# A change to a kernel

A Trainium2 kernel in raw Bass. Each change is traced through the code before it is run; then its result is given, and at the end why.

## The kernel

This version passes the check below. Parts that the changes do not touch are left out, as marked.

~~~python
from contextlib import ExitStack
import numpy as np
import concourse.bass as bass
from concourse import mybir
F = mybir.dt.float32
BF = mybir.dt.bfloat16
I32 = mybir.dt.int32
U32 = mybir.dt.uint32
ALU = mybir.AluOpType
ACT = mybir.ActivationFunctionType
AX = mybir.AxisListType.X
PE_ENGINE = mybir.EngineType.PE
DVE_ENGINE = mybir.EngineType.DVE
N = 3125
NB = 25
# ... lines 16 to 22 left out
class Sem:
    def __init__(self, sem, step, first=0):
        self.sem, self.step, self.first = sem, step, first
        self.n = self.base = 0
    def up(self):
        self.n += 1
        return self.step
    def at(self, k):
        assert k > 0
        return self.first + (self.base + k) * self.step
    def now(self):
        return self.first + self.n * self.step
class Ring:
    def __init__(self, nc, name, size):
        self.slots = [Sem(nc.alloc_semaphore(f"{name}{i}"), 16) for i in range(size)]
    def sem(self, t):
        return self.slots[t % len(self.slots)].sem
    def up(self, t):
        return self.slots[t % len(self.slots)].up()
    def at(self, t):
        s = self.slots[t % len(self.slots)]
        return s.at(t // len(self.slots) + 1)
class Kernel:
    def __init__(self, nc):
        self.nc = nc
        self.sems, self.rings, self.names = {}, {}, 0
# ... lines 49 to 55 stand in the diff
                old = min(self.idle, key=Sem.now)
                self.idle.remove(old)
                self.sems[name] = Sem(old.sem, step, old.now())
            else:
                self.sems[name] = Sem(self.nc.alloc_semaphore(name), step)
            if lasting:
                self.lasting.add(name)
        return self.sems[name]
    def ring(self, name, size):
# ... lines 65 to 67 left out
    def begin(self):
        self.idle += [s for name, s in self.sems.items() if name not in self.lasting]
        self.sems = {name: s for name, s in self.sems.items() if name in self.lasting}
        for s in self.sems.values():
            s.base = s.n
        for r in self.rings.values():
            for s in r.slots:
                s.base = s.n
# ... lines 76 to 78 left out
    def alloc(self, es):
        def sb(n, shape, dt=F):
            return es.enter_context(self.nc.sbuf_tensor(self.nm(n), shape, dt))
        return sb
    def dram(self, name, shape, dt=F):
        return self.nc.dram_tensor(name, shape, dt).ap()
def fence(k):
    nc, met = k.nc, k.sem("fence_met", lasting=True)
    nc.vector.drain().then_inc(met.sem, met.up())
    nc.scalar.drain().then_inc(met.sem, met.up())
    nc.tensor.drain().then_inc(met.sem, met.up())
    nc.sync.drain().then_inc(met.sem, met.up())
    nc.vector.wait_ge(met.sem, met.now())
    nc.scalar.wait_ge(met.sem, met.now())
    nc.tensor.wait_ge(met.sem, met.now())
    nc.sync.wait_ge(met.sem, met.now())
    nc.gpsimd.wait_ge(met.sem, met.now())
def chain(k, op, *args, **kw):
    done = k.sem("vector_step", lasting=True)
    k.nc.vector.wait_ge(done.sem, done.now())
    return op(*args, **kw).then_inc(done.sem, done.up())
def step(k, ins):
    done = k.sem("vector_step", lasting=True)
    return ins.then_inc(done.sem, done.up())
def after_steps(k, engine):
    done = k.sem("vector_step", lasting=True)
    engine.wait_ge(done.sem, done.now())
def bc(ap, shape):
    return ap.to_broadcast(shape)
# ... lines 108 to 111 left out
def mm(k, out, lhsT, rhs, start=True, stop=True):
    return k.nc.tensor.matmul(out, lhsT, rhs, start=start, stop=stop, skip_group_check=True)
def gather(k, out, table, index, rows):
    return k.nc.gpsimd.indirect_dma_start(
        out=out, out_offset=None, in_=table, in_offset=bass.IndirectOffsetOnAxis(ap=index, axis=0),
# ... lines 117 to 120 left out
class Offsets:
    def __init__(self, k, engine, offs, top):
        self.k, self.engine, self.offs, self.top = k, engine, offs, top
        self.at = None
    def __call__(self, t):
        if self.at != t // 8:
            self.at = t // 8
            n = min(8, self.offs.shape[1] - 8 * self.at)
            _, self.regs = self.k.nc.values_load_multi_w_load_instructions(
                self.offs[0:1, 8 * self.at:8 * self.at + n], engines=[self.engine], min_val=0, max_val=self.top,
                skip_runtime_bounds_check_because="a tile's block is at most 24 by construction")
        return self.regs[t % 8]
# ... lines 133 to 141 left out
    k.iof = al("iof", [128, 128], F)
# ... lines 143 to 145 left out
    k.tiles = al("tiles", [128, 576], F)
# ... lines 147 to 164 left out
        vec = nc.vector
# ... lines 166 to 178 left out
        self.name, self.T, self.bits, self.half = name, T, bits, 64.0 * E
# ... lines 180 to 183 left out
        self.st = al(f"st_{name}", [128, 26])
        self.dl = al(f"dl_{name}", [128, T])
        self.src = al(f"src_{name}", [128, T], U32)
        self.blk = al(f"blk_{name}", [128, self.C])
        self.blk128 = al(f"blk128_{name}", [128, self.C])
        self.window = al(f"window_{name}", [128, self.C], U32)
def int_parts(t, src):
# ... lines 191 to 194 left out
    if len(src.shape) == 1:
        part = lambda a, b, n: (t[a:b, 0:n], src[a * c:a * c + (b - a) * n].rearrange("(p c) -> p c", c=n))
    else:
        part = lambda a, b, n: (t[a:b, 0:n, :].rearrange("p a b -> p (a b)"),
                                src[a * c:a * c + (b - a) * n, :].rearrange("(p c) w -> p (c w)", c=n))
    parts = [part(0, even, c)]
# ... lines 201 to 207 left out
        sb = k.alloc(es)
        self.first = sb("keys", [128, 1, 512])
# ... lines 210 to 216 left out
        self.last = sb("last", [1, 3, 128], I32)
# ... lines 218 to 223 left out
        self.blk = [g.blk for g in graphs]
        self.blk128 = [g.blk128 for g in graphs]
        self.window = [g.window for g in graphs]
def make_keys(k, e, a, x, wl):
    nc = k.nc
    vec, act, sp = nc.vector, nc.scalar, nc.sync
    J = 416
    ei = a['L1_ffn_edge_index']
    with ExitStack() as es:
        sb = k.alloc(es)
# ... lines 234 to 236 left out
        at = sb("at", [128, J, 3])
        far, whole, low = sb("far", [128, 512]), sb("whole", [128, 512], I32), sb("low", [128, 512], I32)
        head = sb("head", [128, 512], I32)
        first = sb("first", [128, 3])
        cleared, loaded = k.sem("edges_cleared"), k.sem("edges_loaded", 16)
# ... lines 242 to 244 left out
        parts = [q for t, name in zip(cols, ('dst', 'src', 'edge_type_8')) for q in int_parts(t, a[name])]
        parts_at = int_parts(at, a['edge_attr_3'])
        kA, kB, kn = (t.bitcast(I32) for t in (e.first[:, 0, :], e.later[:, 0, :], e.later[:, 1, :]))
        def sync():
            sp.wait_ge(cleared.sem, cleared.at(5))
            for to, of in parts:
                sp.dma_start(to, of).then_inc(loaded.sem, loaded.up())
            for t, row in zip(cols_n, (1, 0)):
                sp.dma_start(t[:, :], ei[row, :].rearrange("(p c) -> p c", c=512)).then_inc(loaded_n.sem, loaded_n.up())
            for to, of in parts_at:
                sp.dma_start(to, of).then_inc(loaded_at.sem, loaded_at.up())
# ... lines 256 to 264 left out
        def scalar():
            act.wait_ge(loaded_at.sem, loaded_at.at(len(parts_at)))
            act.copy(e.rows[:, :, 1:4], at[:, :, :]).then_inc(put.sem, put.up())
# ... lines 268 to 273 left out
        def joined(key, bits):
# ... lines 275 to 284 left out
        def vector():
            for t, fill in zip(cols, (4095, 0, 0)):
                vec.memset(t[:, :], fill).then_inc(cleared.sem, cleared.up())
            vec.memset(at[:, :, :], 0.0).then_inc(cleared.sem, cleared.up())
            vec.memset(x[:, 24 * D:], 0.0).then_inc(cleared.sem, cleared.up())
# ... lines 290 to 297 left out
            vec.wait_ge(loaded.sem, loaded.at(len(parts)))
# ... lines 299 to 316 left out
def onehots8(k, out, places, t):
    halves = places[:, t:t + 8].rearrange("p (a b) -> p a b", a=2)
    return k.nc.vector.tensor_tensor(out.rearrange("p n (a b) -> p n a b", a=2),
                                     bc(k.io4[:, :, :].unsqueeze(2), [128, 128, 2, 4]),
                                     bc(halves.unsqueeze(1), [128, 128, 2, 4]), ALU.is_equal)
# ... lines 322 to 340 left out
        k, vec = self.k, self.k.nc.vector
# ... lines 342 to 358 left out
        k, vec = self.k, self.k.nc.vector
# ... lines 360 to 386 left out
        k, vec = self.k, self.k.nc.vector
        ii, bit, sign, turn = self.ii, self.bit, self.sign, self.turn
        at = 0
# ... lines 390 to 411 left out
        at = 1 - at
# ... lines 413 to 432 left out
        self.at = at
class FirstTable:
    def __init__(self, k, es, x, h, xT, wl, table):
        sb = k.alloc(es)
# ... lines 437 to 440 left out
        self.sums, self.squares = sb("sums", [128, NB]), sb("squares", [128, NB])
# ... lines 442 to 444 left out
    def begin(self):
        k = self.k
        self.summed, self.meant, self.squared = k.sem("row_sums"), k.sem("row_means"), k.sem("row_squares")
        self.least_set, self.rooted, self.scaled = k.sem("least_set"), k.sem("row_roots"), k.sem("row_scales")
        self.normed, self.turned, self.kept = k.sem("rows_normed"), k.sem("turned"), k.sem("turn_kept")
        self.projected, self.taken = k.sem("projected"), k.sem("projected_kept")
        self.stored = k.ring("table_stored", 6)
    def small(self):
        self.k.nc.vector.memset(self.least[:, :], 1e-5).then_inc(self.least_set.sem, self.least_set.up())
    def spreads(self):
        act = self.k.nc.scalar
        act.wait_ge(self.k.nodes_loaded.sem, self.k.nodes_loaded.now())
        for b in range(NB):
            if b >= 2:
                act.wait_ge(self.summed.sem, self.summed.at(b - 1))
            act.activation(self.junk[:, b % 2, :], self.x3[:, b, :], ACT.Identity,
                           accum_out=self.sums[:, b:b + 1]).then_inc(self.summed.sem, self.summed.up())
        act.wait_ge(self.summed.sem, self.summed.at(NB))
# ... lines 463 to 475 left out
        k, vec = self.k, self.k.nc.vector
# ... lines 477 to 481 left out
    def scalar(self):
        act, k = self.k.nc.scalar, self.k
        act.wait_ge(self.scaled.sem, self.scaled.at(1))
        P = len(self.pairs)
# ... lines 486 to 503 left out
    def tensor(self):
        pe, k = self.k.nc.tensor, self.k
        P = len(self.pairs)
# ... lines 507 to 537 left out
def sort_keys(k, e, m, n, rows):
    nc = k.nc
    vec, act, pe = nc.vector, nc.scalar, nc.tensor
    with ExitStack() as es:
        sb = k.alloc(es)
# ... lines 543 to 548 left out
        begin, count = sb("begin", [128, 26]), sb("count", [128, 25])
        tile, window, above = sb("tile", [128, 5]), sb("window", [128, 5]), sb("above", [128, 5, 24])
        zeros = sb("zeros", [128, PAIRS // 128])
        signed, summed = k.sem("blocks_signed"), k.sem("signs_summed")
# ... lines 553 to 585 left out
        def tiles_of(g, j):
            S, st, C = e.starts[:, 26 * j:26 * j + 26], g.st, g.C
# ... lines 588 to 632 left out
def store_tiles(k, dram, g, rows, stored):
    sp = k.nc.sync
    whole, rest = 128 * 128 * (g.C - 1), g.T - 128 * (g.C - 1)
# ... lines 636 to 640 left out
    vec, C = k.nc.vector, g.C
# ... lines 642 to 644 left out
        ins = vec.tensor_scalar(dl[:, c, :], hi[:, c, :], g.blk128[:, c:c + 1], None, ALU.subtract)
# ... lines 646 to 650 left out
    chain(k, vec.scalar_tensor_tensor, out=flags[:, :, :], in0=hi[:, 0:C, :], scalar=-FILL, in1=match[:, 0:C, :],
          op0=ALU.add, op1=ALU.mult)
    after_steps(k, vec)
    vec.tensor_scalar(flags[:, :, :], flags[:, :, :], FILL, None, ALU.add).then_inc(flagged.sem, flagged.up())
def place_keys(k, e, m):
    nc = k.nc
    vec, act, pe, gp, sp = nc.vector, nc.scalar, nc.tensor, nc.gpsimd, nc.sync
    C = m.C
    with ExitStack() as es:
        sb = k.alloc(es)
# ... lines 661 to 664 left out
        dlb = sb("dlb", [128, C, 128], BF)
# ... lines 666 to 714 left out
class LaterLists:
# ... lines 716 to 718 left out
        sb = k.alloc(es)
# ... lines 720 to 730 left out
        self.dlb = sb("dlb", [128, n.C, 128], BF)
# ... lines 732 to 735 left out
    def joined(self):
# ... lines 737 to 741 left out
        self.turned, self.kept = k.sem("lists_turned"), k.sem("lists_kept")
# ... lines 743 to 747 left out
        for g, keys, of in ((self.n, self.keys_n, 2), (self.m, self.keys_m, 1)):
# ... lines 749 to 754 left out
        for g, of in ((1, 2), (0, 1)):
# ... lines 756 to 780 left out
        k, vec, low = self.k, self.k.nc.vector, self.low
# ... lines 782 to 801 left out
    def tensor(self, i):
# ... lines 803 to 806 left out
        if 0 <= u < 3:
            of = (self.dl, self.src, self.ids)[u]
# ... lines 809 to 814 left out
def gather_attrs(k, n=None):
    gp, ring, cast = k.nc.gpsimd, k.attr_ring, k.attr_cast
# ... lines 817 to 829 left out
def tile_blocks(k, T, st, blk, offsets):
    vec, pe = k.nc.vector, k.nc.tensor
    halves = [(0, min(T, 512))] + ([(512, T)] if T > 512 else [])
    with ExitStack() as es:
        sb = k.alloc(es)
        first = sb("first", [24, 24])
        col = sb("col", [24, 1])
        above = sb("above", [24, T])
        k.begin()
        compared, counted = k.sem("firsts_compared"), k.sem("blocks_counted")
        def vector():
            chain(k, vec.tensor_tensor, first[:, :], st[0:24, 1:25], k.ident[0:24, 0:24], ALU.mult)
            chain(k, vec.tensor_reduce, col[:, :], first[:, :], AX, ALU.add)
            after_steps(k, vec)
            vec.tensor_scalar(above[:, :], k.tiles[0:24, 0:T], col[:, 0:1], None,
                              ALU.is_ge).then_inc(compared.sem, compared.up())
            vec.wait_ge(counted.sem, counted.at(1))
            for h, (u, v) in enumerate(halves):
                step(k, vec.tensor_copy(blk[:, u:v], k.ps[h][:, 0:v - u]))
            after_steps(k, vec)
            for i, (w, o) in enumerate(offsets):
                vec.tensor_scalar(o, blk[32 * i:32 * i + 1, :], float(w), None, ALU.mult)
        def tensor():
            pe.wait_ge(compared.sem, compared.at(1))
            for h, (u, v) in enumerate(halves):
                ins = mm(k, k.ps[h][:, 0:v - u], k.ones[0:24, :], above[:, u:v])
            ins.then_inc(counted.sem, counted.up())
        vector()
        tensor()
        fence(k)
def both_graphs(k, a, x):
# ... lines 861 to 863 left out
    k.T, k.T2, k.first, k.second = m.T, n.T, m, n
# ... lines 865 to 882 left out
    sb = k.alloc(k.layer)
# ... lines 884 to 894 left out
    with ExitStack() as es:
        blk = k.alloc(es)("blk_m", [128, m.T])
        tile_blocks(k, m.T, m.st, blk, ((256, k.off256), (768, k.off768), (24, k.off24), (265, k.off265)))
def edge_flags_dram(k, name, T, TS):
    nc = k.nc
    d = k.dram(f"dsts_{name}", (128 * (TS + 2),))
    with ExitStack() as es:
        s = k.alloc(es)("sent", [TS - T + 1, 128])
        k.begin()
        cleared, stored = k.sem("edges_cleared"), k.sem("sentinels_stored", 16)
# ... lines 905 to 922 left out
        turned, kept, stored = k.sem("turned"), k.sem("turn_kept"), k.ring("rows_stored", 4)
# ... lines 924 to 950 left out
def seg_softmax(k, L, H, C, T, flags, M=None):
    nc = k.nc
    vec, act, pe, sp = nc.vector, nc.scalar, nc.tensor, nc.sync
    Q, J = H * C, T // C
    n = 128 * J
    weigh = M is not None and H > 1
# ... lines 957 to 960 left out
    with ExitStack() as es:
        sb = k.alloc(es)
# ... lines 963 to 968 left out
        first, last = sb("first", [128, n]), begins
# ... lines 970 to 976 left out
        turned, kept, gated = k.sem("turned"), k.sem("turn_kept"), k.sem("row_gates_made")
        scanned, ends_turned = k.sem("scanned"), k.sem("scan_ends_turned")
        joined, carried, maxima = k.sem("carries_joined"), k.sem("carries_turned"), k.sem("maxima_made")
# ... lines 980 to 983 left out
        def tiles(g):
            return slice(*spans[g])
# ... lines 986 to 1120 left out
    vec, act, pe = nc.vector, nc.scalar, nc.tensor
# ... lines 1122 to 1125 left out
        sb = k.alloc(es)
# ... lines 1127 to 1230 left out
    def begin(self):
        self.made = self.k.sem("scores_made")
# ... lines 1233 to 1260 left out
        self.k, self.sb = k, k.alloc(es)
# ... lines 1262 to 1278 left out
def project_rows(k, xT, w, M, projected, taken, at=0):
# ... lines 1280 to 1296 left out
def seg_sum(k, T, table, rows, idx, dl, offs, acc, later, meanwhile):
    nc = k.nc
    vec, pe, gp = nc.vector, nc.tensor, nc.gpsimd
    S, R = 8, 4
    G = T // S
    with ExitStack() as es:
        sb = k.alloc(es)
        k.begin()
        g = sb("g", [128, R * S, D])
        oh = sb("oh", [128, 3 * S, 128])
        off = Offsets(k, DVE_ENGINE, offs, 24 * D)
        gathered, summed = k.ring("group_gathered", 6).slots, k.sem("sums_of_group", lasting=True)
# ... lines 1309 to 1326 left out
        def mark(i):
            if i >= 3:
                vec.wait_ge(summed.sem, summed.at(i - 2))
            for t in range(S * i, S * i + S, 4):
                ins = onehots(k, oh[:, t % (3 * S):t % (3 * S) + 4, :], dl, t)
            ins.then_inc(marked.sem, marked.up())
# ... lines 1333 to 1357 left out
        marked, added = k.sem("onehots_made"), k.sem("tile_added")
# ... lines 1359 to 1365 left out
def seg_mean(k, T, table, dl, ex, out, H, kept, W=D, least=1.0e-30, M=None, own=None, x=None):
    nc = k.nc
    vec, act, pe, gp, sp = nc.vector, nc.scalar, nc.tensor, nc.gpsimd, nc.sync
    S, R, V = 4, 4, D + H * (1 if own is None else 2)
# ... lines 1370 to 1372 left out
    TS = ex.shape[1] // H
# ... lines 1374 to 1376 left out
        sb = k.alloc(es)
        k.begin()
        g = sb("g", [128, R * S, max(V1, W)])
        oh = sb("oh", [128, 3 * S, 128])
        acc = sb("acc", [128, 2, NB * 265])
# ... lines 1382 to 1384 left out
        off = Offsets(k, DVE_ENGINE, k.off265, 24 * 265)
# ... lines 1386 to 1388 left out
        marked, weighed_v, weighed_a = k.sem("onehots_made"), k.sem("rows_weighed_v"), k.sem("rows_weighed_a")
        summed, added, cleared = k.sem("group_summed"), k.sem("tile_added"), k.sem("sums_cleared")
# ... lines 1391 to 1472 left out
        def mark(engine, i, tiles, done):
            if i >= 3:
                engine.wait_ge(summed.sem, summed.at(i - 2))
            for t in range(S * i + tiles.start, S * i + tiles.stop):
                place = oh[:, t % (3 * S), :]
                if H == 1:
                    ins = engine.tensor_scalar(place, k.iof[:, :], dl[:, t:t + 1], ex[:, t:t + 1], ALU.is_equal,
                                               ALU.mult)
                else:
                    ins = engine.tensor_scalar(place, k.iof[:, :], dl[:, t:t + 1], None, ALU.is_equal)
            ins.then_inc(done.sem, done.up())
        def weigh(i):
            wait_rows(vec, i)
            t, n = S * i + on_act, S - on_act
            gv = g[:, rows_at(t, n), 0:D].rearrange("p t (h c) -> p t h c", h=H)
            vec.tensor_tensor(gv, gv, bc(av[:, t:t + n, :].unsqueeze(3), [128, n, H, D // H]),
                              ALU.mult).then_inc(weighed_v.sem, weighed_v.up())
# ... lines 1490 to 1546 left out
class DstMarks:
    def __init__(self, k, es, rows, T, done, R=3):
        sb = k.alloc(es)
        self.k, self.rows, self.T, self.done, self.R = k, rows, T, done, R
        self.rowb = sb("rowb", [128, 2, 2048], BF)
        self.oh = sb("ohT", [128, R, 512], BF)
        self.loaded, self.marked = k.ring("dst_rows_loaded", 2), k.sem("dst_marked")
# ... lines 1554 to 1563 left out
    def mark(self, i):
        vec, c = self.k.nc.vector, i // 4
        if i % 4 == 0:
            vec.wait_ge(self.loaded.sem(c), self.loaded.at(c))
        if i >= self.R:
            self.done(vec, i - self.R)
        vec.tensor_scalar(self.oh[:, i % self.R, :], self.rowb[:, c % 2, 512 * (i % 4):512 * (i % 4) + 512],
                          self.k.pidx[:, 0:1], None, ALU.is_equal).then_inc(self.marked.sem, self.marked.up())
    def of(self, t):
        return self.oh[:, (t // 4) % self.R, 128 * (t % 4):128 * (t % 4) + 128]
class PairCounts:
    def __init__(self, k, es):
        sb = k.alloc(es)
# ... lines 1577 to 1579 left out
        self.same = sb("same", [128, EDGES])
        self.last = sb("last", [128, EDGES])
        self.one = sb("one", [128, EDGES])
        self.part = sb("part", [128, EDGES], I32)
# ... lines 1584 to 1590 left out
        self.joined, self.carried = k.sem("carries_joined"), k.sem("carries_turned")
# ... lines 1592 to 1600 left out
        k, vec = self.k, self.k.nc.vector
# ... lines 1602 to 1618 left out
    def places(self):
        k, vec = self.k, self.k.nc.vector
        part, spot, at = self.part, self.spot, k.pair_at
# ... lines 1622 to 1644 left out
        k, vec = self.k, self.k.nc.vector
# ... lines 1646 to 1654 left out
        chain(k, vec.scalar_tensor_tensor, out=k.pair_count[:, :], in0=self.same[:, :], scalar=self.ends[:, 2:3],
              in1=k.pair_count[:, :], op0=ALU.mult, op1=ALU.add)
def scatter_counts(k, n):
    gp, ring, cast = k.nc.gpsimd, k.pairs_sent, k.index_cast
    S = k.pair_spot.shape[1]
# ... lines 1660 to 1668 left out
def gatv2_logits(k, T, table, xr3, Wr, wr, att_row, att, bias, brow, H, L, kept, sums, h3, own, x):
    nc = k.nc
    vec, act, pe, gp, sp = nc.vector, nc.scalar, nc.tensor, nc.gpsimd, nc.sync
    G, R = T // 4, 4 if H == 4 else 6
    with ExitStack() as es:
        sb = k.alloc(es)
# ... lines 1675 to 1678 left out
        Lv = L.rearrange("p (h t) -> p t h", h=H)
        gathered, stored = k.ring("group_gathered", 6).slots, k.ring("group_stored", 6)
        joined, scaled, relued = k.sem("rows_joined"), k.sem("rows_scaled"), k.sem("leaky_made")
        weighed, summed = k.sem("rows_weighed"), k.sem("heads_summed")
        off = Offsets(k, PE_ENGINE, k.off768, 24 * 3 * D)
# ... lines 1684 to 1816 left out
    vec, sp = nc.vector, nc.sync
    with ExitStack() as es:
        sb = k.alloc(es)
# ... lines 1820 to 1841 left out
class DstRows:
    def __init__(self, k, xT, wr, h3, xr3, rest):
        self.k, self.xT, self.wr, self.h3, self.xr3, self.rest = k, xT, wr, h3, xr3, rest
        self.loaded, self.projected, self.taken = k.sem("weights_loaded", 16), k.sem("projected"), k.sem("projected_kept")
        self.part_a, self.part_v = k.sem("parts_kept_a"), k.sem("parts_kept_v")
    def part(self, b, j):
        return self.xr3[:, 3 * D * b + D * j:3 * D * b + D * (j + 1)]
# ... lines 1849 to 1857 left out
        vec, xT = self.k.nc.vector, self.xT
# ... lines 1859 to 1877 left out
def gat_layer(k, table, kept, xT, Wr, att, bias, brow, H, acc, x=None):
    T, TS = k.T, k.TS
    with ExitStack() as es:
        sb = k.alloc(es)
        L = sb("L", [128, H * TS])
# ... lines 1883 to 1889 left out
        M = sb("M", [128, H * TS])
        seg_softmax(k, L[:, :], H, 32 if H == 4 else 112, TS, k.m_flags, M[:, :])
        seg_mean(k, T, table, k.dlA, L[:, :], acc[:, :], H, kept, M=M[:, :], own=own[:, :, :], x=x)
def turned_pairs(k, h3, made, n_made, xT, by_vector, late):
    pe, vec, act = k.nc.tensor, k.nc.vector, k.nc.scalar
# ... lines 1895 to 1897 left out
        return sum(by_vector(q) for q in range(i + 1))
# ... lines 1899 to 1914 left out
    def keep_v(i):
        if 0 <= i < len(pairs) and by_vector(i):
            vec.wait_ge(turned.sem, turned.at(i + 1))
            to, of = halves(i)
            vec.tensor_copy(to, of).then_inc(kept_v.sem, kept_v.up())
    def keep_a(i):
        if 0 <= i < len(pairs) and not by_vector(i):
            act.wait_ge(turned.sem, turned.at(i + 1))
            to, of = halves(i)
# ... lines 1924 to 1935 left out
    vec, act = nc.vector, nc.scalar
# ... lines 1937 to 1969 left out
    sb = k.alloc(k.pair_lists)
# ... lines 1971 to 1983 left out
def slice_weights(k, a, xT, xn, sw):
    nc = k.nc
    vec, act, pe, sp = nc.vector, nc.scalar, nc.tensor, nc.sync
    with ExitStack() as es:
        sb = k.alloc(es)
# ... lines 1989 to 1999 left out
        loaded, cleared = k.sem("weights_loaded", 16), k.sem("weights_cleared")
# ... lines 2001 to 2008 left out
        def sync():
# ... lines 2010 to 2014 left out
            sp.wait_ge(cleared.sem, cleared.at(1))
# ... lines 2016 to 2049 left out
        def scalar():
            for i in range(4):
                act.wait_ge(turned.sem, turned.at(i + 1))
                act.copy(wxT[:, i, :], k.ps[i][:, 0:D]).then_inc(turn_kept.sem, turn_kept.up())
# ... lines 2054 to 2059 left out
        def vector():
            vec.memset(ws[:, :], 0.0).then_inc(cleared.sem, cleared.up())
# ... lines 2062 to 2101 left out
def slice_attention(k, a, Pm, pp):
    nc = k.nc
    vec, act, pe, sp = nc.vector, nc.scalar, nc.tensor, nc.sync
    with ExitStack() as es:
        sb = k.alloc(es)
# ... lines 2107 to 2113 left out
        st = sb("st", [128, 4, D + 1])
# ... lines 2115 to 2121 left out
        at = sb("at", [64, 8, 64])
# ... lines 2123 to 2128 left out
        ready, made, kept = k.sem("heads_ready"), k.sem("heads_made"), k.sem("heads_kept")
# ... lines 2130 to 2233 left out
def slices_back(k, x, a, sw, Pm):
    nc = k.nc
    vec, act, pe = nc.vector, nc.scalar, nc.tensor
    with ExitStack() as es:
# ... lines 2238 to 2259 left out
        def apply(b):
            pe.wait_ge(kept.sem, kept.at(b + 1))
            if b == 0:
                pe.wait_ge(moved.sem, moved.now())
# ... lines 2264 to 2301 left out
def relation_tables(k, x, xT, table, later, ahead, w, wl, brow):
# ... lines 2303 to 2305 left out
    with ExitStack() as es:
# ... lines 2307 to 2314 left out
        def sync():
# ... lines 2316 to 2325 left out
            for q in stored.slots:
                sp.wait_ge(q.sem, q.now())
# ... lines 2328 to 2347 left out
        def vector():
            ahead.wait(vec)
            vec.tensor_tensor(x3, x3, bc(brow[:, :].unsqueeze(1), [128, NB, D]), ALU.add).then_inc(biased.sem,
                                                                                               biased.up())
            vec.wait_ge(later.loaded.sem, later.loaded.now())
# ... lines 2353 to 2363 left out
        def scalar():
            for i in range(1, 4 * NB, 2):
                act.wait_ge(projected.sem, projected.at(i + 1))
                wait_slot(act, i)
                act.copy(buf[:, i % 6, :], k.ps[2 + i % 4][:, :]).then_inc(kept_a.sem, kept_a.up())
# ... lines 2369 to 2373 left out
def stage_l1_gnn(k, x, a):
# ... lines 2375 to 2378 left out
    with ExitStack() as es:
# ... lines 2380 to 2398 left out
        fence(k)
# ... lines 2400 to 2423 left out
def top2_gates(k, sc, E, gates):
    vec = k.nc.vector
    with ExitStack() as es:
# ... lines 2427 to 2434 left out
        io = bc(k.iof[:, 0:E].unsqueeze(1), [128, NB, E])
        def vector():
# ... lines 2437 to 2439 left out
            chain(k, vec.tensor_tensor, gates, io, bc(mf[:, :, 0:1], [128, NB, E]), ALU.is_equal)
            chain(k, vec.tensor_tensor, gates, gates, bc(w[:, :, 0:1], [128, NB, E]), ALU.mult)
            chain(k, vec.tensor_tensor, t1[:, :, :], io, bc(mf[:, :, 1:2], [128, NB, E]), ALU.is_equal)
            chain(k, vec.tensor_tensor, t1[:, :, :], t1[:, :, :], bc(w[:, :, 1:2], [128, NB, E]), ALU.mult)
            chain(k, vec.tensor_tensor, gates, gates, t1[:, :, :], ALU.add)
        vector()
        fence(k)
def second_lists(k):
    T = k.second.T
    k.gate_lists = ExitStack()
    sb = k.alloc(k.gate_lists)
# ... lines 2451 to 2471 stand in the diff
        self.w, self.x, self.h, self.ad3, self.asr, self.adr = wg, x, h, ad3, asr, adr
        self.table, self.own = table, own
        self.tmp, self.ad = sb("tmp", [128, NB, 16]), sb("ad", [128, NB, 4])
    def begin(self):
        Scores.begin(self)
        self.rows, self.stored = self.k.sem("gate_rows_made"), self.k.sem("gate_rows_stored", 16)
    def sync(self):
        sp, wide = self.k.nc.sync, self.table.rearrange("(b p) c -> p b c", p=128)
# ... lines 2480 to 2484 left out
    def vector(self):
# ... lines 2486 to 2489 left out
        for b0, b1, of in self.places():
            step(k, vec.tensor_copy(h[:, b0:b1, 0:16], of))
        after_steps(k, vec)
        for i, (r, o) in enumerate(((self.asr, h[:, :, 16:20]), (self.adr, ad[:, :, :]))):
            if i:
                vec.wait_ge(rows.sem, rows.at(1))
            step(k, vec.tensor_tensor(tmp[:, :, :], h[:, :, 0:16], bc(r[:, :].unsqueeze(1), [128, NB, 16]), ALU.mult))
            after_steps(k, vec)
            vec.tensor_reduce(o, tmp[:, :, :].rearrange("p b (h c) -> p b h c", h=4), AX,
# ... lines 2499 to 2508 left out
def gate_logits(k, a, T, table, gs, ad3, L, xT, ys):
# ... lines 2510 to 2516 left out
    with ExitStack() as es:
# ... lines 2518 to 2531 left out
        off = Offsets(k, PE_ENGINE, k.n12, 24 * 12)
        marks = DstMarks(k, es, k.n_rows, T, lambda eng, i: eng.wait_ge(spread_done.sem, spread_done.at(i + 1)), RM)
        Lh = L.rearrange("p (h t) -> p h t", h=4)
        Lv = Lh[:, :, 0:T]
# ... lines 2536 to 2619 left out
        def spread(i):
            pe.wait_ge(marks.marked.sem, marks.marked.at(i + 1))
# ... lines 2622 to 2644 left out
        def cut_rows(i):
            act.wait_ge(gathered[i % R].sem, gathered[i % R].at(4 * (i // R + 1)))
            r = 4 * (i % R)
            act.copy(gs[:, 4 * i:4 * i + 4, 0:20], wide[:, r:r + 4, 0:20]).then_inc(cut.sem, cut.up())
# ... lines 2649 to 2663 left out
        def finish(c):
# ... lines 2665 to 2668 left out
            chain(k, vec.scalar_tensor_tensor, out=Lv[:, :, s], in0=Lv[:, :, s], scalar=0.2, in1=Lv[:, :, s],
                  op0=ALU.mult, op1=ALU.max)
        def vector():
            vec.memset(Lh[:, :, T:], 0.0)
            for i in range(RM):
                marks.mark(i)
            for n in range(steps + 1):
                for i in range(groups_by(n), groups_by(n + 1)):
                    if i + RM < G:
                        marks.mark(i + RM)
# ... lines 2679 to 2691 left out
        fence(k)
class ExpertOutputs:
    R = 10
    def __init__(self, k, es, ys):
# ... lines 2696 to 2700 left out
        self.first = [s.now() for s in self.loaded.slots]
# ... lines 2702 to 2707 left out
def add_experts(k, x, gates, outputs):
# ... lines 2709 to 2720 left out
            outputs.wait(vec, b)
            for e in range(E):
                if e >= 1:
                    vec.wait_ge(added.sem, added.at(E * b + e))
                vec.scalar_tensor_tensor(out=x3[:, b, :], in0=outputs.y[:, b % R, e, :], scalar=gates[:, b, e:e + 1],
                                         in1=x3[:, b, :], op0=ALU.mult, op1=ALU.add).then_inc(added.sem, added.up())
    sync()
    vector()
    fence(k)
# ... lines 2730 to 2793 stand in the diff
                              ALU.subtract).then_inc(rests.sem, rests.up())
        def split_second(q):
# ... lines 2796 to 2833 stand in the diff
        fence(k)
def gate_scores(k, acc, h, own, rows16, sc):
    nc = k.nc
    vec, act = nc.vector, nc.scalar
    bg, lg, lb = rows16
    with ExitStack() as es:
        sb = k.alloc(es)
        k.begin()
# ... lines 2842 to 2846 left out
        v = acc[:, :].rearrange("p (b c) -> p b c", b=NB)
# ... lines 2848 to 2850 left out
        def row16(r):
            return bc(r[:, :].unsqueeze(1), [128, NB, 16])
        def vector():
# ... lines 2854 to 2872 left out
            for s, w3 in enumerate((c3, h[:, :, 0:16])):
                w = w3.rearrange("p b (h c) -> p b h c", h=4)
                step(k, vec.tensor_tensor(w, w, bc(both[:, s, :, :].unsqueeze(3), [128, NB, 4, 4]), ALU.mult))
            chain(k, vec.tensor_tensor, c3, c3, h[:, :, 0:16], ALU.add)
            chain(k, vec.tensor_tensor, c3, c3, row16(bg), ALU.add)
            chain(k, vec.tensor_reduce, mu[:, :], c3, AX, ALU.add)
            chain(k, vec.tensor_scalar, mu[:, :], mu[:, :], 1.0 / 16, None, ALU.mult)
            chain(k, vec.tensor_tensor, c3, c3, bc(mu[:, :].unsqueeze(2), [128, NB, 16]), ALU.subtract)
            chain(k, vec.tensor_tensor, tmp[:, :, :], c3, c3, ALU.mult)
            chain(k, vec.tensor_reduce, mu[:, :], tmp[:, :, :], AX, ALU.add)
# ... lines 2883 to 2887 left out
            chain(k, vec.tensor_tensor, c3, c3, bc(mu[:, :].unsqueeze(2), [128, NB, 16]), ALU.mult)
# ... lines 2889 to 2891 left out
            chain(k, vec.tensor_reduce, sc[:, :, 0:4], c3.rearrange("p b (h e) -> p b e h", h=4), AX, ALU.add)
# ... lines 2893 to 2901 left out
def stage_l1_ffn(k, x, a):
# ... lines 2903 to 2905 left out
    with ExitStack() as es:
# ... lines 2907 to 2909 left out
        with ExitStack() as e2:
# ... lines 2911 to 2926 left out
            gs = s2("gs", [128, T, 24])
            L = s2("L", [128, 4 * k.TS2])
            gate_logits(k, a, T, table, gs, ad3, L[:, :], xT, ys)
            M = s2("M", [128, 4 * k.TS2])
            scatter_counts(k, EDGES - k.pairs_begun)
            seg_softmax(k, L[:, :], 4, 32, k.TS2, k.n_flags, M[:, :])
            acc = s2("acc", [128, NB * 24])
# ... lines 2934 to 2955 left out
def convolutions(k, x, xn, xT, dinv, ahead, w1, w2, b1, b2):
# ... lines 2957 to 2960 left out
    with ExitStack() as es:
# ... lines 2962 to 2972 left out
        summed, x_made = k.sem("block_summed"), k.sem("residual_made")
# ... lines 2974 to 2976 left out
        def sync():
            ring_done(k, sp, k.pairs_sent)
            for u in range(2 * NB):
                if u >= R:
                    sp.wait_ge(summed.sem, summed.at(u - R + 1))
# ... lines 2982 to 3010 left out
        def sums(u, tab, taken):
# ... lines 3012 to 3017 left out
            ins.then_inc(summed.sem, summed.up())
# ... lines 3019 to 3033 left out
        def scalar():
# ... lines 3035 to 3037 left out
            for b in range(NB):
# ... lines 3039 to 3046 left out
                act.copy(rowT[:, b % 2, :], k.ps[6][:, 0:D]).then_inc(kept.sem, kept.up())
                act.wait_ge(squared.sem, squared.at(b + 1))
                act.activation(nr[:, b:b + 1], nr[:, b:b + 1], ACT.Sqrt).then_inc(rooted.sem, rooted.up())
        def vector():
# ... lines 3051 to 3057 left out
            vec.tensor_tensor(x3, x3, bc(b2[:, :].unsqueeze(1), [128, NB, D]), ALU.add).then_inc(x_made.sem, x_made.up())
# ... lines 3059 to 3067 left out
            for b in range(NB):
                vec.wait_ge(summed.sem, summed.at(NB + b + 1))
# ... lines 3070 to 3076 left out
        def row_made(b):
            r = row[:, b % 2, :]
            vec.wait_ge(summed.sem, summed.at(b + 1))
# ... lines 3080 to 3132 left out
def route(k, mf, C, E, T, pos, ohE, offsets, node, spot=None):
    nc = k.nc
    vec, pe = nc.vector, nc.tensor
    with ExitStack() as es:
# ... lines 3137 to 3144 left out
        st = sb("st", [128, E])
# ... lines 3146 to 3154 left out
        tiles = sb("tiles", [128, 2, C, T], BF)
        nf = sb("nf", [128, T])
        marked, ranked = k.sem("experts_marked"), k.sem("experts_ranked")
        rows_marked, tiles_marked, found = k.sem("rows_marked"), k.sem("tiles_marked"), k.sem("nodes_found")
        parts = [slice(c0, min(c0 + 512 // E, C)) for c0 in range(0, C, 512 // E)]
        def first(i):
            return 0 if spot is None else NB * i + 1
        def tensor():
            pe.wait_ge(marked.sem, marked.at(1))
# ... lines 3164 to 3176 left out
        def vector():
# ... lines 3178 to 3182 left out
            vec.tensor_tensor(O[:, :, :], bc(k.iof[:, 0:E].unsqueeze(1), [128, C, E]),
                              bc(mf.unsqueeze(2), [128, C, E]), ALU.is_equal).then_inc(marked.sem, marked.up())
# ... lines 3185 to 3221 left out
            for i in range(C // NB):
# ... lines 3223 to 3225 left out
                vec.tensor_tensor(rows[:, :, :], bc(k.iof[:, :].unsqueeze(1), [128, NB, 128]),
                                  bc(row[:, c].unsqueeze(2), [128, NB, 128]),
                                  ALU.is_equal).then_inc(rows_marked.sem, rows_marked.up())
# ... lines 3229 to 3263 left out
class RouterRows(Scores):
# ... lines 3265 to 3268 left out
    def begin(self):
        k = self.k
        Scores.begin(self)
        self.cleared, self.biases = k.sem("weights_cleared"), k.sem("biases_loaded", 16)
    def first_vector(self):
        k, vec = self.k, self.k.nc.vector
        vec.memset(self.bf[:, :, :], 0.0).then_inc(self.cleared.sem, self.cleared.up())
        k.nc.sync.wait_ge(self.cleared.sem, self.cleared.at(1))
# ... lines 3277 to 3279 left out
    def vector(self):
        k, vec = self.k, self.k.nc.vector
        vec.wait_ge(self.biases.sem, self.biases.at(6))
        vec.wait_ge(self.cleared.sem, self.cleared.at(1))
# ... lines 3284 to 3293 left out
    def begin(self):
        RouterRows.begin(self)
        self.weights_turned, self.weights_kept = self.k.sem("weights_turned"), self.k.sem("weights_kept")
# ... lines 3297 to 3496 left out
def l3_tables(k, a, xT, h3, ad3, table, ew, ahead, w, acol, we):
# ... lines 3498 to 3500 left out
    with ExitStack() as es:
# ... lines 3502 to 3506 left out
        rest = sb("rest", [128, 4, D])
# ... lines 3508 to 3626 left out
def l3_logits(k, h3, ad3, a32, ew, table, kept, L, bias, x):
# ... lines 3628 to 3631 left out
    Lv = L.rearrange("p (h t) -> p h t", h=8)[:, :, 0:T]
    Lt = L.rearrange("p (h t) -> p t h", h=8)
    with ExitStack() as es:
# ... lines 3635 to 3645 left out
        joined, relued, weighed = k.sem("pair_spread"), k.sem("relu_made"), k.sem("relu_weighed")
        summed, collected, taken = k.sem("heads_summed"), k.sem("linear_kept"), k.sem("pair_taken")
        off = Offsets(k, PE_ENGINE, k.off768, 24 * 3 * D)
# ... lines 3649 to 3775 left out
def edge_columns(k, a, acol, we, loaded):
    sp = k.nc.sync
    k.begin()
    cleared = k.sem("weights_cleared")
# ... lines 3780 to 3787 left out
def stage_l3_gnn(k, x, a):
# ... lines 3789 to 3791 left out
    with ExitStack() as es:
        sb = k.alloc(es)
        L = sb("L", [128, 8 * k.TS])
# ... lines 3795 to 3938 left out
def add_two(k, x3, ys, weight):
    nc = k.nc
    vec, sp = nc.vector, nc.sync
    S, R = 5, 6
# ... lines 3943 to 4069 left out
~~~

## The check

Each version is built for the chip and then run in the instruction-level simulator with its race detector on. The run must end, and the outputs must be finite and agree with the reference within bounds. A version can fail by a data race, a semaphore race, a deadlock, NaN or inf, wrong values, a read of memory that it has not written, or a refusal by the build. The simulator fills memory that was never written with NaN and refuses most reads of bytes that still belong to an earlier tile.

## Change 1, to the kernel above

~~~diff
--- before.py
+++ after.py
@@ -49,7 +49,8 @@
         self.idle, self.lasting = [], set()
         self.bounds = {}
         self.edges = ExitStack()
-        self.ps = [nc.alloc_psum_tensor(f"ps{i}", [128, 512], F) for i in range(8)]
+        self.sums = nc.alloc_psum_tensor("ps", [128, 8 * 512], F)
+        self.ps = [self.sums[:, 512 * i:512 * (i + 1)] for i in range(8)]
     def sem(self, name, step=1, lasting=False):
         if name not in self.sems:
             if self.idle and not lasting:
@@ -2451,21 +2452,12 @@
     k.dl2, k.xs2 = k.second.dl, k.second.src
     k.n_flags, k.n_rows = k.second.flags, k.second.rows
     k.n12 = sb("n12", [1, T], I32)
-    k.same = sb("same", [128, T])
-    k.nend = sb("nend", [1, NB], I32)
+    k.n128 = sb("n128", [1, T], I32)
 def finish_second(k):
-    nc = k.nc
-    vec = nc.vector
     e = k.second
-    T = e.T
     with ExitStack() as e2:
-        blk = k.alloc(e2)("blk", [128, T])
-        tile_blocks(k, T, e.st, blk, ((12, k.n12[0:1, :]),))
-        k.begin()
-        vec.memset(k.same[:, 0:1], 0.0)
-        vec.tensor_tensor(k.same[:, 1:T], blk[:, 1:T], blk[:, 0:T - 1], ALU.is_equal)
-        vec.tensor_scalar(k.nend[:, :], e.st[0:1, 1:NB + 1], 24.0, -24.0, ALU.mult, ALU.add)
-        fence(k)
+        blk = k.alloc(e2)("blk", [128, e.T])
+        tile_blocks(k, e.T, e.st, blk, ((12, k.n12[0:1, :]), (128, k.n128[0:1, :])))
 class GateRows(Scores):
     def __init__(self, k, sb, x, h, ad3, ahead, wg, asr, adr, table, own):
         Scores.__init__(self, k, 16, ahead)
@@ -2730,64 +2722,62 @@
 def gate_sums(k, T, gs, L, M, acc):
     nc = k.nc
     vec, act, pe = nc.vector, nc.scalar, nc.tensor
-    Lv = L.rearrange("p (h t) -> p h t", h=4)[:, :, 0:T]
-    Lt = L.rearrange("p (h t) -> p t h", h=4)[:, 0:T, :]
-    Mv = M.rearrange("p (h t) -> p h t", h=4)[:, :, 0:T]
-    Q = T // 8
+    Lv = L.rearrange("p (h t) -> p h t", h=4)
+    Lt = L.rearrange("p (h t) -> p t h", h=4)
+    Mv = M.rearrange("p (h t) -> p h t", h=4)
+    Q, P = T // 8, 8
     with ExitStack() as es:
         sb = k.alloc(es)
         k.begin()
-        oh = sb("oh", [128, 3, 128, 8], BF)
+        oh = sb("oh", [128, 4, 128, 8], BF)
         dlb = sb("dlb", [128, T], BF)
         parts = sb("parts", [128, 2, Q, 3, 24], BF)
         rest = sb("rest", [128, 2, Q, 24])
         weighed, cast, rests = k.sem("rows_weighed"), k.sem("parts_cast"), k.sem("rests_made")
         marked, split_made, rounded = k.sem("onehots_made"), k.sem("values_split"), k.sem("digits_rounded")
-        summed, kept = k.sem("gate_tile_summed"), k.sem("gate_tiles_kept")
-        joined, scanned = k.sem("tops_joined"), k.sem("column_scanned")
-        off = Offsets(k, DVE_ENGINE, k.nend, 24 * (T - 1))
-        gf = gs[:, :, :].rearrange("p t c -> p (t c)")
+        summed, joined, cleared = k.sem("gate_tile_summed"), k.sem("tops_joined"), k.sem("sums_cleared")
+        off = Offsets(k, PE_ENGINE, k.n128, 24 * 128)
+        v = acc.rearrange("p (b c) -> p b c", b=NB)
+        def tiles(q):
+            return slice(Q * q, Q * (q + 1))
+        def values(q):
+            return gs[:, tiles(q), :]
+        def part(q, j):
+            return parts[:, q % 2, :, j, :]
         def tensor():
+            pe.wait_ge(cleared.sem, cleared.at(1))
             for t in range(T):
-                bk, q = (t // 8) % 8, t // Q
+                q = t // Q
                 if t % 8 == 0:
                     pe.wait_ge(marked.sem, marked.at(t // 8 + 1))
                 if t % Q == 0:
                     pe.wait_ge(split_made.sem, split_made.at(q + 1))
-                if t % 8 == 0 and t >= 64:
-                    pe.wait_ge(kept.sem, kept.at(t // 8 - 7))
-                for j in range(3):
-                    ins = mm(k, k.ps[bk][:, 24 * (t % 8):24 * (t % 8) + 24], oh[:, (t // 8) % 3, :, t % 8],
-                             parts[:, q % 2, t % Q, j, :], start=(j == 0), stop=(j == 2))
-                ins.then_inc(summed.sem, summed.up())
-        def values(q):
-            return gs[:, Q * q:Q * (q + 1), :]
-        def part(q, j):
-            return parts[:, q % 2, :, j, :]
+                ins = mm(k, k.sums[:, bass.ds(off(t), 72)], oh[:, (t // 8) % 4, :, t % 8],
+                         parts[:, q % 2, t % Q, :, :].rearrange("p j c -> p (j c)"), start=False, stop=False)
+                if t % 8 == 7 or t % Q == Q - 1:
+                    ins.then_inc(summed.sem, summed.up())
+        def summed_tile(t):
+            return sum(1 for u in range(t + 1) if u % 8 == 7 or u % Q == Q - 1)
         def scalar():
-            act.copy(gs[:, :, 16:20].rearrange("p t h -> p h t"), Lv).then_inc(joined.sem, joined.up())
-            act.copy(gs[:, :, 20:24].rearrange("p t h -> p h t"), Mv).then_inc(joined.sem, joined.up())
-            act.wait_ge(weighed.sem, weighed.at(1))
-            act.wait_ge(joined.sem, joined.at(2))
-            cast_first(0)
-            cast_second(0)
-            for i in range(T + 8):
-                t = i - 8
-                if t >= 0 and t % 8 == 7:
-                    act.wait_ge(summed.sem, summed.at(t + 1))
-                    act.copy(gs[:, t - 7:t + 1, :].rearrange("p t c -> p (t c)"),
-                             k.ps[(t // 8) % 8][:, 0:192]).then_inc(kept.sem, kept.up())
-                if i < T and i % Q == 24 and i // Q < 7:
-                    cast_first(i // Q + 1)
-                if i < T and i % Q == 40 and i // Q < 7:
-                    cast_second(i // Q + 1)
-        def cast_first(q):
-            if q >= 2:
-                act.wait_ge(summed.sem, summed.at(Q * (q - 1)))
-            act.copy(part(q, 0), values(q)).then_inc(cast.sem, cast.up())
-        def cast_second(q):
-            act.wait_ge(rests.sem, rests.at(q + 1))
-            act.copy(part(q, 1), rest[:, q % 2, :, :]).then_inc(cast.sem, cast.up())
+            for q in range(P):
+                s = tiles(q)
+                if q == 0:
+                    act.copy(k.sums[:, 0:128 * NB], bc(k.iof[:, 0:1], [128, 128 * NB])
+                             ).then_inc(cleared.sem, cleared.up())
+                act.copy(gs[:, s, 16:20].rearrange("p t h -> p h t"), Lv[:, :, s]).then_inc(joined.sem, joined.up())
+                act.copy(gs[:, s, 20:24].rearrange("p t h -> p h t"), Mv[:, :, s]).then_inc(joined.sem, joined.up())
+                act.wait_ge(weighed.sem, weighed.at(q + 1))
+                act.wait_ge(joined.sem, joined.at(2 * q + 2))
+                if q >= 2:
+                    act.wait_ge(summed.sem, summed.at(summed_tile(Q * (q - 1) - 1)))
+                act.copy(part(q, 0), values(q)).then_inc(cast.sem, cast.up())
+                act.wait_ge(rests.sem, rests.at(q + 1))
+                act.copy(part(q, 1), rest[:, q % 2, :, :]).then_inc(cast.sem, cast.up())
+        def weigh(q):
+            s = tiles(q)
+            g4 = gs[:, s, 0:16].rearrange("p t (h c) -> p t h c", h=4)
+            vec.tensor_tensor(g4, g4, bc(Lt[:, s, :].unsqueeze(3), [128, Q, 4, 4]),
+                              ALU.mult).then_inc(weighed.sem, weighed.up())
         def split_first(q):
             vec.wait_ge(cast.sem, cast.at(2 * q + 1))
             vec.tensor_tensor(rest[:, q % 2, :, :], values(q), part(q, 0),
@@ -2796,38 +2786,34 @@
             vec.wait_ge(cast.sem, cast.at(2 * q + 2))
             vec.tensor_tensor(part(q, 2), rest[:, q % 2, :, :], part(q, 1),
                               ALU.subtract).then_inc(split_made.sem, split_made.up())
-        def scan(r, c0, n):
-            first, last = 128 * r, T if r == 3 else 128 * (r + 1)
-            vec.wait_ge(kept.sem, kept.at(last // 8))
-            if r > 0:
-                vec.wait_ge(scanned.sem, scanned.at(24 * r))
-            for c in range(c0, c0 + n):
-                vec.tensor_tensor_scan(gs[:, first:last, c], k.same[:, first:last], gs[:, first:last, c],
-                                       0.0 if r == 0 else gs[:, first - 1, c:c + 1], ALU.mult,
-                                       ALU.add).then_inc(scanned.sem, scanned.up())
+        def mark(i):
+            if i >= 4:
+                vec.wait_ge(summed.sem, summed.at(summed_tile(8 * i - 25)))
+            onehots8(k, oh[:, i % 4, :, :], dlb, 8 * i).then_inc(marked.sem, marked.up())
         def vector():
-            g4 = gs[:, :, 0:16].rearrange("p t (h c) -> p t h c", h=4)
-            vec.tensor_tensor(g4, g4, bc(Lt.unsqueeze(3), [128, T, 4, 4]), ALU.mult).then_inc(weighed.sem, weighed.up())
+            weigh(0)
             vec.tensor_copy(dlb[:, :], k.dl2[:, :]).then_inc(rounded.sem, rounded.up())
             vec.wait_ge(rounded.sem, rounded.at(1))
-            for q in range(3):
-                onehots8(k, oh[:, q, :, :], dlb, 8 * q).then_inc(marked.sem, marked.up())
+            mark(0)
             split_first(0)
+            mark(1)
+            weigh(1)
             split_second(0)
-            for i in range(T):
-                if i < T and i % Q == 28 and i // Q < 7:
-                    split_first(i // Q + 1)
-                if i < T and i % Q == 48 and i // Q < 7:
-                    split_second(i // Q + 1)
-                if 24 <= i < T and i % 8 == 0:
-                    vec.wait_ge(summed.sem, summed.at(i - 16))
-                    onehots8(k, oh[:, (i // 8) % 3, :, :], dlb, i).then_inc(marked.sem, marked.up())
-                if i % 8 == 4 and i >= 160 and i % 128 >= 32 and i % 128 < 80:
-                    scan(i // 128 - 1, 4 * (i % 128 // 8 - 4), 4)
-            scan(3, 0, 24)
-            vec.wait_ge(scanned.sem, scanned.at(96))
-            for b in range(NB):
-                step(k, vec.tensor_copy(acc[:, 24 * b:24 * (b + 1)], gf[:, bass.ds(off(b), 24)]))
+            for i in range(2, T // 8):
+                mark(i)
+                q, r = divmod(8 * i, Q)
+                if q + 1 < P:
+                    if 8 <= r < 16:
+                        split_first(q + 1)
+                    if 24 <= r < 32:
+                        split_second(q + 1)
+                    if 40 <= r < 48 and q + 2 < P:
+                        weigh(q + 2)
+            vec.wait_ge(summed.sem, summed.now())
+            for b in range(0, NB, 4):
+                n = min(4, NB - b)
+                of = k.ps[b // 4][:, 0:128 * n].rearrange("p (b x) -> p b x", b=n)[:, :, 0:72]
+                step(k, vec.tensor_reduce(v[:, b:b + n, :], of.rearrange("p b (j c) -> p b c j", j=3), AX, ALU.add))
         tensor()
         scalar()
         vector()
~~~

### Trace

**Step 1. The hunks in order.**
- `Kernel.__init__`: eight PSUM tensors become one, `self.sums` [128, 4096] fp32. `k.ps[i]` becomes the slice of columns 512i to 512i+512, which is bank i.
- `second_lists`: `k.same` [128, T] and `k.nend` go, and `k.n128` [1, T] I32 comes in.
- `finish_second`: `tile_blocks` gets a second offset pair `(128, k.n128[0:1, :])`. The block that computed `same` and `nend` goes.
- `gate_sums`, head: `oh` grows to 4 slots, `kept` and `scanned` go, `cleared` comes in, and `off` loads on PE from `k.n128`.
- `tensor`: one 72-column matmul per tile into `k.sums[:, bass.ds(off(t), 72)]`, with start=False.
- `scalar`: clears 3200 PSUM columns, then for each q joins L and M and casts the parts.
- `vector`: `scan` and the column copies go. `weigh(q)`, `mark(i)` and a new schedule of splits come in, and a `tensor_reduce` out of PSUM ends it.

**Step 2. PSUM geometry.** 8 * 512 * 4 = 16384 bytes per partition, which is all of PSUM. Slice i starts on a bank boundary. The largest offset is 24 * 128 = 3072, and 3072 + 72 = 3144 lies inside the cleared 128 * 25 = 3200. A window starts at a multiple of 128 and is 72 long, so it never crosses a bank. Whether left-out lines use `k.ps[i]` in a way that only a tensor handle allows is not visible.

**Step 3. Who writes `n128`?** `tile_blocks` runs `vec.tensor_scalar(o, blk[32 * i:32 * i + 1, :], float(w), ...)`. For i=1 it reads partition 32 of `blk`. Every partition of `blk` holds the same count, because the stationary operand is `k.ones[0:24, :]`. The fence at the end of `tile_blocks` orders this before the PE register loads.

**Step 4. Does start=False need written bits in a known state?** The clear writes `k.iof[:, 0:1]` broadcast. Its fill is left out; the name and the `is_equal` uses indicate a ramp whose column 0 is 0. The Trainium skill's PSUM page states that a zero seed with no first_mm matmul gives the same answer whether a bit is set (add) or clear (overwrite). `pe.wait_ge(cleared.sem, cleared.at(1))` orders the clear before the first matmul. 3200 elements are under ScalarE's 4K PSUM limit. Three column groups j accumulate separately, and the reduce over j adds them. The seed question closes, given that column 0.

**Step 5. One-hot slots and the `summed` counts.** The increment fires at `t % 8 == 7 or t % Q == Q - 1`, and `summed_tile(t)` counts exactly those events. `mark(4)` waits for `summed_tile(7)` = 1, the end of group 0, which used slot 0. `mark(i)` waits for tile 8i-25 = 8(i-4)+7, the last reader of slot i % 4. Slot reuse is covered.

**Step 6. Parts reuse on ScalarE.** At q=2 it waits for `summed_tile(Q - 1)`, the last reader of parts slot 0. VectorE writes part 2 only after `cast.at(2q + 2)`, which comes after that wait. This also holds.

**Step 7. The size of Q.** T is not printed. The passing code called `split_second` at `i % Q == 48`, which happens only if Q exceeds 48. So Q is at least 49.

**Step 8. Does every q in 0..7 get a `weigh`, a `split_first` and a `split_second`?** Before the loop, VectorE issues `weigh(0)`, the `dlb` copy, `mark(0)`, `split_first(0)`, `mark(1)`, `weigh(1)`, `split_second(0)`. The loop is `for i in range(2, T // 8)` with `q, r = divmod(8 * i, Q)`.
- i=2: 8i=16, q=0, r=16. `8 <= r < 16` is false, and so is `24 <= r < 32`. Only `mark(2)` is issued.
- i=3: 8i=24, q=0, r=24. `split_second(1)` is issued.
- i=4: r=32, nothing but the mark.
- i=5: r=40, so `weigh(2)`.
- Middle trip, with Q=67 taken as an example: i=10 gives 80 = 67 + 13, q=1, r=13, so `split_first(2)`.

For q=0, r equals 8i, and the window [8, 16) contains only i=1. That trip lies before the loop's start at 2. The straight-line prologue calls `split_first(0)` and not `split_first(1)`. For q ≥ 1 a window of width 8 walked in steps of 8 catches exactly one i. So `split_first(1)` is never emitted, for any Q above 48.

**Step 9. What do the waits do without it?** `rests` is incremented only in `split_first`.
- ScalarE, q=0: clear, two joins, `weighed.at(1)` met, cast becomes 1. `rests.at(1)` is met by `split_first(0)`, and cast becomes 2.
- ScalarE, q=1: joined reaches 4, `weighed.at(2)` is met by `weigh(1)`, and the part 0 copy makes cast 3. Then comes `act.wait_ge(rests.sem, rests.at(q + 1))`, a wait for 2 increments of `rests`, when only 1 was made.
- VectorE: after `mark(2)` and `mark(3)`, `split_second(1)` waits for `cast.at(4)`. The fourth cast is the ScalarE copy behind the blocked wait.

The second `rests` increment would have to come from `split_first(2)`, later on the VectorE queue, behind the blocked wait. ScalarE waits for VectorE and VectorE for ScalarE.

**Step 10. Can another engine release them?** Only VectorE increments `rests` and only ScalarE increments `cast`. PE takes its tiles of q=0 as far as the marks for groups 0 to 3 allow, 32 tiles. It then stops at `marked.at(5)`, since `mark(4)` is behind the blocked wait. Nothing on gpsimd or sync touches these two semaphores. Idle semaphore reuse starts `first` at the old value, so no surplus count helps. The cycle is the same on every schedule.

**Step 11. The remaining places.** The final reduce covers b=0, 4, ..., 24. The last has n=1 and reads `k.ps[6][:, 0:128]`, cut to 72, inside the cleared region. It has one PSUM input and an SBUF output. Whether `acc`, on which `acc.rearrange` is called, is passed as an access pattern is not visible, since the call line is left out. `oh` grows by 2048 bytes per partition; the total cannot be formed. The strided stationary operand keeps step 8 as before.

**Step 12. Weighing.** The seed, bank crossing and slot reuse hold on the printed lines. The missing `split_first(1)` is certain. It stops ScalarE at `rests.at(2)` and VectorE at `cast.at(4)` before any output of this stage exists. A build refusal through `acc.rearrange`, the register-offset PSUM output or space would come earlier, but nothing printed shows one. The forecast is a deadlock in `gate_sums`.

Verdict before the run: it deadlocks (chance of passing: 3 in 100).

### Result

The version deadlocked.

~~~text
DeadlockException: Deadlock detected!
simulate(): machine quiescent with 20 timeline(s) still parked — deadlock:
  core 0 I-64883: parked on SemWait { wait: SyncWait { sync_type: semaphore, id: 118, ant_name: Some("second_edges_loaded"), wait_mode: sem_ge_imm, wait_value: Some(340), wait_reg: None }, receive_overhead_ns: 12 }
  core 0 I-68549: parked on SemWait { wait: SyncWait { sync_type: semaphore, id: 124, ant_name: Some("least_set"), wait_mode: sem_ge_imm, wait_value: Some(334), wait_reg: None }, receive_overhead_ns: 8 }
  core 0 I-68611: parked on SemWait { wait: SyncWait { sync_type: semaphore, id: 125, ant_name: Some("row_roots"), wait_mode: sem_ge_imm, wait_value: Some(334), wait_reg: None }, receive_overhead_ns: 7 }
[cut]
~~~

## Trying a fix

Step 8 found this fault. The printed waits, likely reused semaphores under old names, fit steps 9 and 10: `row_roots` 334 as `rests.at(2)`, `least_set` 334 as `cast.at(4)`, `second_edges_loaded` 340 as `marked.at(5)`. The rest of the message is cut. The prologue must supply `split_first(1)`.

~~~diff
--- before.py
+++ after.py
@@ -2800,4 +2800,5 @@
             weigh(1)
             split_second(0)
+            split_first(1)
             for i in range(2, T // 8):
                 mark(i)
~~~

`split_first(1)` waits for `cast.at(3)`, which ScalarE reaches from `rests.at(1)` and `weighed.at(2)`, both supplied earlier. It raises `rests` to 2 and so frees cast 4 and `split_second(1)`. Later windows each contain one trip, and `rest` slots alternate safely. No space or semaphore is added. The risk left is a fault the deadlock hid: the never executed PSUM accumulation at a register offset, its zero seed, or the final reduce. Chance of passing: 84 in 100.

The patched version passed the check.

The pass confirms that the missing `split_first(1)` was the fault, in the simulator only, as the patched version was not run on a chip. The patch cures it. It puts VectorE's wait for `cast.at(3)` ahead of `mark(2)`. "The prologue must supply" is too strong: a loop from 1, with `mark(1)` moved into it, would do too. The try exchanged two of the parked names. `scalar()` is emitted before `vector()`, so the lower number, I-68549, is ScalarE's wait and I-68611 is VectorE's. If each wait and each operation counts as one instruction, the printed code puts `cast.at(4)` on VectorE exactly 62 instructions after `rests.at(2)` on ScalarE, as the two numbers do. So `least_set` is most likely `rests.at(2)` and `row_roots` `cast.at(4)`. Both wait for 334, and the cycle is the same. The try's "never executed" is also wrong: PE could stop at `marked.at(5)` only after issuing the accumulating matmuls of 32 tiles onto the seed. What had not run was the rest of the accumulation and the final reduce, and no result had been compared.

## Why change 1 failed

The rule comes from the code: a wait needs as many increments as it counts, and the one that completes the count may not stand behind a wait that depends on it. Before the change, VectorE's loop `for i in range(T)` visited every `i`, so the tests `i % Q == 28` and `i % Q == 48` met their trips for the first q as well. A chip would hang too, since the Trainium skill's page on debugging hangs lists unsatisfiable semaphore waits as a cause (not run).

The trace in hindsight. Steps 8 and 9 decided it, and both hold. Step 3 rested on the unprinted contents of `k.ones`, and step 4 on column 0 of `k.iof` being zero. The deadlock itself shows that the build accepted the register-offset PSUM output and the space. The patched version keeps the seed, the 72-column windows, the final reduce and the `acc.rearrange` call unchanged, so its pass supports them in the simulator.

To carry over. When a software-pipelined schedule is rewritten as a prologue plus a loop over windows of a remainder, list every stage index that is issued, from the loop's real first trip. A window that falls before that trip drops its stage unless the prologue issues it, and another engine may await that stage's increment.
